# A change to a kernel

A Trainium2 kernel in raw Bass. Each change is traced through the code before it is run; then its result is given, and at the end why.

## The inputs

From the reference program:

~~~python
kernel_name = 'mk_seq_postln_d1_jaxref_r4_b9f589'
~~~

The reference program's inputs, by name, type and shape:

~~~text
L0_attn_x: float32 [4, 1024, 256]
L0_attn_W_in: float32 [1024, 256]
L0_attn_conv_w: float32 [512, 1, 4]
L0_attn_conv_b: float32 [512]
L0_attn_W_x: float32 [33, 512]
L0_attn_W_dt: float32 [512, 1]
L0_attn_b_dt: float32 [512]
L0_attn_A_log: float32 [16]
L0_attn_D: float32 [512]
L0_attn_W_out: float32 [256, 512]
L0_ffn_router_w: float32 [8, 256]
L0_ffn_expert_w1: float32 [8, 1024, 256]
L0_ffn_expert_b1: float32 [8, 1024]
L0_ffn_expert_w2: float32 [8, 256, 1024]
L0_ffn_expert_b2: float32 [8, 256]
~~~

## The kernel

This version passes the check below. Parts that the changes do not touch are left out, as marked.

~~~python
from contextlib import ExitStack
import numpy as np
import concourse.bass as bass
from concourse import mybir
ALU = mybir.AluOpType
ACT = mybir.ActivationFunctionType
AXX = mybir.AxisListType.X
F32 = mybir.dt.float32
I32 = mybir.dt.int32
U32 = mybir.dt.uint32
F32R = mybir.dt.float32r
P = 128
SEQS, SEQ, DIM = 4, 1024, 256
INNER, STATE, TAPS = 512, 16, 4
FF, EXPERTS, TOPK = 1024, 8, 2
TOKENS = SEQS * SEQ
T = 512
BLOCKS = TOKENS // T
HALVES = SEQ // T
KC = DIM // P
EC = INNER // P
TT = T // P
ROW = DIM + 4
REGION = TOKENS + P
SLOTS = TOKENS * TOPK // P + EXPERTS - 1
TRASH = TOKENS * TOPK
EPS = 1e-5
S_RING = 4
P_RING = 3
B_RING = 3
C_RING = 2
C_LAG = 2
DA_RING = 3
PIECES, PW = 16, 256
W_LOADS = 4
W_RING = 3
Y_RING = 4
X_RING = 4
POOL_DBX = [1] * STATE
POOL_HC = [0] * STATE
def hold(eng, held):
    eng.sem_inc(held, 1)
def setup(nc, d, t):
    with ExitStack() as ctx:
        loaded = ctx.enter_context(nc.semaphore("setup_loaded"))
        pool_done = ctx.enter_context(nc.semaphore("setup_pool"))
        exp_done = ctx.enter_context(nc.semaphore("setup_exp"))
        dve_done = ctx.enter_context(nc.semaphore("setup_dve"))
        block = ctx.enter_context(nc.Block())
        loads = [(t.w_in, d.w_in.rearrange("(k p) n -> p k n", p=P)),
                 (t.conv_w, d.conv_w), (t.conv_b, d.conv_b),
                 (t.w_x, d.w_x.rearrange("(c p) n -> p c n", p=P)),
                 (t.w_dt, d.w_dt), (t.dt_col, d.dt_col), (t.b_dt, d.b_dt),
                 (t.neg_a, d.a_log.partition_broadcast(P)),
                 (t.d_col, d.d_skip),
                 (t.w_out, d.w_out.rearrange("(c p) n -> p c n", p=P)),
                 (t.router, d.router.rearrange("(k p) n -> p k n", p=P))]
        @block.sync
        def _(sp):
            for dst, src in loads:
                sp.dma_start(dst[:], src).then_inc(loaded, 16)
        @block.gpsimd
        def _(pool):
            nc.gpsimd.memset(t.ident[:], 0.0).then_inc(pool_done, 1)
            nc.gpsimd.memset(t.before[:], 1.0).then_inc(pool_done, 1)
            nc.gpsimd.memset(t.ones[:], 1.0).then_inc(pool_done, 1)
            nc.gpsimd.memset(t.minus_half[:], -0.5).then_inc(pool_done, 1)
            nc.gpsimd.iota(t.iota_e[:], pattern=[[1, EXPERTS]], base=0, channel_multiplier=0).then_inc(pool_done, 1)
            nc.gpsimd.iota(t.iota_t[:], pattern=[[2 * P, TT]], base=0, channel_multiplier=2).then_inc(pool_done, 1)
            pool.wait_ge(pool_done, 6)
            nc.gpsimd.affine_select(out=t.ident[:], in_=t.ident[:], compare_op=ALU.not_equal, fill=1.0, base=0,
                                    pattern=[[-1, P]], channel_multiplier=1).then_inc(pool_done, 1)
            nc.gpsimd.affine_select(out=t.before[:], in_=t.before[:], compare_op=ALU.is_gt, fill=0.0, base=0,
                                    pattern=[[1, P]], channel_multiplier=-1).then_inc(pool_done, 1)
        @block.scalar
        def _(act):
            act.wait_ge(loaded, 16 * len(loads))
            nc.scalar.activation(t.neg_a[:], t.neg_a[:], ACT.Exp).then_inc(exp_done, 1)
        @block.vector
        def _(dve):
            nc.vector.memset(t.zeros[:], 0.0)
            nc.vector.memset(t.base[:], 0.0)
            dve.wait_ge(pool_done, 8)
            nc.vector.tensor_copy(t.iota_ef[:], t.iota_e[:])
            nc.vector.tensor_copy(t.token2[:], t.iota_t[:])
            dve.wait_ge(exp_done, 1)
            nc.vector.tensor_scalar(t.neg_a[:], t.neg_a[:], -1.0, None, ALU.mult)
            for c in range(EC):
                nc.vector.tensor_scalar(t.diag_d[:, c, :], t.ident[:], t.d_col[:, c:c + 1], None, ALU.mult)
                nc.vector.tensor_scalar(t.w_xdt[:, c, :], t.ones[:], t.dt_col[:, c:c + 1], None, ALU.mult)
            nc.vector.memset(t.xp[:, :, T:T + TAPS - 1], 0.0).then_inc(dve_done, 1)
            dve.wait_ge(dve_done, 1)
def mamba(nc, d, t):
    with ExitStack() as ctx:
        def sb(name, shape, dt=F32):
            return ctx.enter_context(nc.sbuf_tensor(name, shape, dt))
        def ps(name, shape):
            return ctx.enter_context(nc.psum_tensor(name, shape, F32))
        def sem(name):
            return ctx.enter_context(nc.semaphore(name))
        x_t = sb("x_t", [P, 2, KC, T])
        x_tok = sb("x_tok", [P, TT, DIM])
        xc = sb("xc", [P, 2, EC, T])
        dt = sb("dt", [P, 2, EC, T])
        u = sb("u", [P, 2, EC, T])
        ssm = sb("ssm", [2 * STATE, T])
        cut = [0]
        def view(*shape):
            size = int(np.prod(shape))
            at, cut[0] = cut[0], cut[0] + size
            assert cut[0] <= t.arena.shape[1]
            names = "abcd"[:len(shape)]
            return t.arena[:, at:at + size].rearrange(
                f"p ({' '.join(names)}) -> p {' '.join(names)}", **dict(zip(names, shape)))
        scan = view(S_RING, EC, T + 1)
        assert cut[0] >= PIECES * 2 * PW
        prod = view(P_RING, EC, T)
        decay = view(DA_RING, EC, T + 1)
        raw = view(2, PW)
        parts = view(2, 2, PW)
        b_row = view(B_RING, T)
        c_row = view(C_RING, T)
        carry = sb("carry", [P, STATE, EC])
        ys = sb("ys", [P, EC, T])
        xrow = sb("xrow", [P, 2, TT, ROW])
        x1_t = sb("x1_t", [P, TT, KC, P])
        stats = sb("stats", [P, TT, 6])
        mv = sb("mv", [P, TT, 2])
        var = sb("var", [P, 2 * TT])
        rstd = sb("rstd", [P, TT])
        shift = sb("shift", [P, TT])
        logit = sb("logit", [P, TT, EXPERTS])
        ex = sb("ex", [P, TT, EXPERTS])
        mx = sb("mx", [P, TT])
        top = sb("top", [P, TT, 8])
        idx = sb("idx", [P, TT, 8], U32)
        wk = sb("wk", [P, TT, TOPK])
        ek = sb("ek", [P, TT, TOPK])
        onehot = sb("onehot", [P, TT, TOPK, EXPERTS])
        member = sb("member", [P, TT + 1, EXPERTS])
        rank = sb("rank", [P, TT, EXPERTS])
        rk = sb("rk", [P, TT, TOPK])
        pos = sb("pos", [P, 2, TT, TOPK], U32)
        MAX_J = TOKENS // P
        cut[0] = S_RING * EC * (T + 1)
        thresholds_i = view(MAX_J).bitcast(I32)
        slot_i = view(SLOTS).bitcast(I32)
        tail_i = view(EXPERTS).bitcast(I32)
        pad_i = view(1).bitcast(I32)
        thresholds = view(MAX_J)
        over = view(EXPERTS, MAX_J)
        n_slots = view(EXPERTS)
        ends = view(EXPERTS)
        passed = view(SLOTS, EXPERTS)
        slot_start = view(SLOTS)
        slot_valid = view(SLOTS)
        tail_f = view(EXPERTS)
        tail_row = view(ROW)
        assert cut[0] <= (S_RING + P_RING) * EC * T
        y_ps = ps("y_ps", [P, EC, T])
        in_ps = ps("in_ps", [P, 2, T])
        aux_ps = ps("aux_ps", [P, T])
        out_ps = ps("out_ps", [P, 2, DIM])
        xt_loaded = [sem(f"xt_loaded{k}") for k in range(2)]
        xtok_loaded = sem("xtok_loaded")
        inproj_done = sem("inproj_done")
        halo_done = sem("halo_done")
        xp_done = sem("xp_done")
        tap_done = sem("tap_done")
        silu_done = sem("silu_done")
        ssm_ps_done = sem("ssm_ps_done")
        ssm_done = sem("ssm_done")
        bc_stored = sem("bc_stored")
        b_loaded = [sem(f"b_loaded{k}") for k in range(B_RING)]
        c_loaded = [sem(f"c_loaded{k}") for k in range(C_RING)]
        z_done = sem("z_done")
        z_read = sem("z_read")
        ln_done = sem("ln_done")
        dt_done = sem("dt_done")
        u_done = sem("u_done")
        carried_in = sem("carried_in")
        carried_out = sem("carried_out")
        decay_done = sem("decay_done")
        dbx_pool, dbx_dve = sem("dbx_pool"), sem("dbx_dve")
        hc_pool, hc_dve = sem("hc_pool"), sem("hc_dve")
        scan_done = sem("scan_done")
        sum_done = sem("sum_done")
        ys_done = sem("ys_done")
        outproj_done = sem("outproj_done")
        pre_done = sem("pre_done")
        stats_done = sem("stats_done")
        norm_chain = sem("norm_chain")
        rstd_done = sem("rstd_done")
        x1_done = sem("x1_done")
        x1_stored = [sem(f"x1_stored{k}") for k in range(2)]
        turned = sem("turned")
        turned_read = sem("turned_read")
        logit_ps_done = sem("logit_ps_done")
        logit_done = sem("logit_done")
        route = sem("route")
        shifted = sem("shifted")
        place_chain = sem("place_chain")
        ex_done = sem("ex_done")
        member_done = sem("member_done")
        rank_ps_done = sem("rank_ps_done")
        rank_read = sem("rank_read")
        pos_done = sem("pos_done")
        early_sent = [sem(f"early_sent{k}") for k in range(2)]
        late_sent = [sem(f"late_sent{k}") for k in range(2)]
        early_free = sem("early_free")
        late_free = sem("late_free")
        cut_done = sem("cut_done")
        made = sem("made")
        chain = sem("chain")
        tails_known = sem("tails_known")
        tails_stored = sem("tails_stored")
        first_loaded = sem("first_loaded")
        raw_loaded = [sem(f"raw_loaded{k}") for k in range(2)]
        high_done = sem("high_done")
        low_done = sem("low_done")
        parts_stored = [sem(f"parts_stored{k}") for k in range(2)]
        held_sp, held_act, held_dve, held_pool = sem("held_sp"), sem("held_act"), sem("held_dve"), sem("held_pool")
        block = ctx.enter_context(nc.Block())
        n_pd, n_ph = sum(POOL_DBX), sum(POOL_HC)
        def earlier(i, n, k):
            return (i, n - k) if n >= k else (i - 1, n - k + STATE)
        def slot_before(i, n, ring):
            return (i, n - ring) if n >= ring else (i - 1, max(m for m in range(STATE) if m % ring == n))
        def known_past(i):
            return not isinstance(i, int) or i >= 0
        def wait_dbx(eng, i, n):
            if not known_past(i):
                return
            if POOL_DBX[n]:
                eng.wait_ge(dbx_pool, n_pd * i + sum(POOL_DBX[:n + 1]))
            else:
                eng.wait_ge(dbx_dve, (STATE - n_pd) * i + n + 1 - sum(POOL_DBX[:n + 1]))
        def wait_hc(eng, i, n):
            if not known_past(i):
                return
            if POOL_HC[n]:
                eng.wait_ge(hc_pool, n_ph * i + sum(POOL_HC[:n + 1]))
            else:
                eng.wait_ge(hc_dve, (STATE - n_ph) * i + n + 1 - sum(POOL_HC[:n + 1]))
        def wait_past(eng, s, per, i, n):
            if known_past(i):
                eng.wait_ge(s, per * i + n)
        def wait_row(eng, loaded, i, n):
            ring = len(loaded)
            a_block = len(range(n % ring, STATE, ring))
            eng.wait_ge(loaded[n % ring], 16 * a_block * i + 16 * (n // ring + 1))
# ... lines 252 to 263 left out
        def store_tails(eng, experts):
            eng.wait_ge(tails_known, 1)
            for e in experts:
                row = eng.value_load(t.tail_at[0:1, e:e + 1], min_val=0, max_val=EXPERTS * REGION)
                eng.dma_start(d.rows[bass.ds(row, P), :], tail_row[:]).then_inc(tails_stored, 16)
        @block.sync
        def _(sp):
            def step(i, half, scans, front, back, place):
                f, r, fp, rp = i + 1, i - 1, 1 - half, 1 - half
                if front:
                    wait_past(sp, sum_done, STATE, f - 2, KC * EC + 2)
                    hold(sp, held_sp)
                    sp.dma_start(x_t[:, fp], d.x_t[f]).then_inc(xt_loaded[fp], 16)
                if back:
                    wait_past(sp, pre_done, TT, r - 1, TT)
                    hold(sp, held_sp)
                    sp.dma_start(x_tok[:], d.x_tok[r]).then_inc(xtok_loaded, 16)
                def load_b(n):
                    if n == 0:
                        sp.wait_ge(bc_stored, 16 * i + 16)
                        hold(sp, held_sp)
                    wait_dbx(sp, *slot_before(i, n, B_RING))
                    hold(sp, held_sp)
                    sp.dma_start(b_row[:, n % B_RING], d.bc[i, n, :].partition_broadcast(P))\
                        .then_inc(b_loaded[n % B_RING], 16)
                def load_c(i, n):
                    wait_hc(sp, *earlier(i, n, C_RING))
                    hold(sp, held_sp)
                    sp.dma_start(c_row[:, n % C_RING], d.bc[i, STATE + n, :].partition_broadcast(P))\
                        .then_inc(c_loaded[n % C_RING], 16)
                for n in range(STATE):
                    if back and n < C_LAG:
                        load_c(i - 1, n - C_LAG + STATE)
                    if scans:
                        if n >= C_LAG:
                            load_c(i, n - C_LAG)
                        load_b(n)
# ... lines 301 to 351 left out
                def sum_states(n):
                    wait_hc(pe, i, n)
                    if n == 0:
                        wait_past(pe, ys_done, 1, i - 1, 1)
                    for c in range(EC):
                        last = nc.tensor.matmul(y_ps[:, c, :], t.ident[:], prod[:, n % P_RING, c, :],
                                                start=(n == 0), stop=(n == STATE - 1))
                    last.then_inc(sum_done, 1)
# ... lines 360 to 386 left out
                def logits():
                    pe.wait_ge(turned_read, 2 * (i - 2) + 2)
                    for j in range(TT):
                        for k in range(KC):
                            last = nc.tensor.matmul(aux_ps[:, j * EXPERTS:(j + 1) * EXPERTS], x1_t[:, j, k, :],
                                                    t.router[:, k, :], start=(k == 0), stop=(k == KC - 1))
                    last.then_inc(logit_ps_done, 1)
# ... lines 394 to 434 left out
                def halo():
                    wait_past(act, tap_done, (TAPS - 1) * EC, f - 1, (TAPS - 1) * EC)
                    wait_past(act, dt_done, 1, f - 1, 1)
                    src = t.xp[:, :, T:T + TAPS - 1] if fp == 1 else t.zeros[:, :, 0:TAPS - 1]
                    nc.scalar.copy(t.xp[:, :, 0:TAPS - 1], src).then_inc(halo_done, 1)
# ... lines 440 to 448 left out
                def silu():
                    act.wait_ge(tap_done, (TAPS - 1) * EC * (f + 1))
                    nc.scalar.activation(xc[:, fp], xc[:, fp], ACT.Silu).then_inc(silu_done, 1)
                def ssm_out():
                    act.wait_ge(ssm_ps_done, f + 1)
                    wait_past(act, bc_stored, 16, f - 1, 16)
                    nc.scalar.copy(ssm[:], aux_ps[0:2 * STATE, :]).then_inc(ssm_done, 1)
                    act.wait_ge(ssm_done, f + 1)
                    hold(act, held_act)
                    act.dma_start(d.bc[f], ssm[:]).then_inc(bc_stored, 16)
                def normed():
                    act.wait_ge(rstd_done, 2 * (r + 1))
                    for j in range(TT):
                        nc.scalar.activation(xrow[:, 1 - half, j, 0:DIM], xrow[:, 1 - half, j, 0:DIM], ACT.Identity,
                                             bias=shift[:, j:j + 1], scale=rstd[:, j:j + 1]).then_inc(x1_done, 1)
                def store_x1():
                    act.wait_ge(x1_done, TT * r + TT)
                    hold(act, held_act)
                    act.dma_start(d.x1[r], xrow[:, 1 - half, :, 0:DIM]).then_inc(x1_stored[1 - half], 16)
                def z_parts(c):
                    act.wait_ge(z_done, f + 1)
                    if c == 0:
                        wait_past(act, decay_done, STATE, f - 2, STATE)
                    nc.scalar.activation(t.xp[:, c, 0:T], in_ps[:, 0, :], ACT.Abs,
                                         bias=t.b_dt[:, c:c + 1], scale=t.w_dt[:, c:c + 1]).then_inc(z_read, 1)
                    nc.scalar.activation(dt[:, fp, c, :], in_ps[:, 0, :], ACT.Relu,
                                         bias=t.b_dt[:, c:c + 1], scale=t.w_dt[:, c:c + 1]).then_inc(z_read, 1)
                def soft_tail():
                    act.wait_ge(z_read, 2 * EC * (f + 1))
                    nc.scalar.activation(t.xp[:, :, 0:T], t.xp[:, :, 0:T], ACT.Exp, scale=-1.0).then_inc(ln_done, 1)
                    act.wait_ge(ln_done, 2 * f + 1)
                    nc.scalar.activation(t.xp[:, :, 0:T], t.xp[:, :, 0:T], ACT.Ln, bias=t.ones[:, 0:1])\
                        .then_inc(ln_done, 1)
                def carry_in(n):
                    wait_hc(act, *earlier(i, n, S_RING))
                    if par == 1:
                        act.wait_ge(carried_out, STATE * ((i - 1) // 2) + n + 1 if isinstance(i, int)
                                    else 8 * (i - 1) + n + 1)
                    src = carry[:, n, :].unsqueeze(2) if par == 1 else t.zeros[:, :, 0:1]
                    nc.scalar.copy(scan[:, n % S_RING, :, 0:1], src).then_inc(carried_in, 1)
                def carry_out(n):
                    act.wait_ge(scan_done, STATE * i + n + 1)
                    nc.scalar.copy(carry[:, n, :].unsqueeze(2), scan[:, n % S_RING, :, T:T + 1])\
                        .then_inc(carried_out, 1)
                def decays(n):
                    if n == 0:
                        act.wait_ge(dt_done, i + 1)
                    wait_past(act, scan_done, STATE, *[(a, b + 1) for a, b in [slot_before(i, n, DA_RING)]][0])
                    nc.scalar.activation(decay[:, n % DA_RING, :, 1:], dt[:, par], ACT.Exp,
                                         scale=t.neg_a[:, n:n + 1]).then_inc(decay_done, 1)
                def y_silu():
                    act.wait_ge(sum_done, STATE * (r + 1))
                    wait_past(act, outproj_done, 2, r - 1, 2)
                    nc.scalar.activation(ys[:], y_ps[:], ACT.Silu).then_inc(ys_done, 1)
                def turned_out(h):
                    act.wait_ge(turned, 2 * (i - 2) + h + 1)
                    wait_past(act, logit_ps_done, 1, i - 3, 1)
                    nc.scalar.copy(x1_t[:, 2 * h:2 * h + 2].rearrange("p j k q -> p (j k q)"),
                                   in_ps[:, 1, :] if h == 0 else aux_ps[:])\
                        .then_inc(turned_read, 1)
                def router_exp():
                    act.wait_ge(shifted, i - 1)
                    nc.scalar.activation(ex[:], ex[:], ACT.Exp).then_inc(ex_done, 1)
# ... lines 512 to 520 left out
                def high_part(n):
                    act.wait_ge(raw_loaded[n % 2], 8 * PIECES * i + 16 * (n // 2) + 16)
                    if not isinstance(i, int) or PIECES * i + n >= 2:
                        act.wait_ge(parts_stored[n % 2], 8 * PIECES * i + 16 * (n // 2))
                    nc.scalar.copy(parts[:, n % 2, 0].bitcast(F32R), raw[:, n % 2]).then_inc(high_done, 1)
# ... lines 526 to 581 left out
        LINKS = 11
        PLACE_LINKS = 6
        @block.vector
        def _(dve):
            def step(i, half, scans, front, back, place):
# ... lines 587 to 594 left out
                    nc.vector.scalar_tensor_tensor(out=xc[:, fp, c, :], in0=src, scalar=t.conv_w[:, c, col:col + 1],
                                                   in1=xc[:, fp, c, :], op0=ALU.mult, op1=ALU.add)\
                        .then_inc(tap_done, 1)
                def step_sizes():
                    dve.wait_ge(ln_done, 2 * f + 2)
                    nc.vector.tensor_tensor(dt[:, fp], dt[:, fp], t.xp[:, :, 0:T], ALU.add).then_inc(dt_done, 1)
                    dve.wait_ge(dt_done, f + 1)
                    wait_dbx(dve, f - 2, STATE - 1)
                    nc.vector.tensor_tensor(u[:, fp], dt[:, fp], xc[:, fp], ALU.mult).then_inc(u_done, 1)
                def dbx(n):
                    wait_row(dve, b_loaded, i, n)
                    dve.wait_ge(carried_in, STATE * i + n + 1)
                    dve.wait_ge(u_done, i + 1)
                    nc.vector.tensor_tensor(scan[:, n % S_RING, :, 1:], u[:, par],
                                            b_row[:, n % B_RING:n % B_RING + 1, :].broadcast_to([P, EC, T]), ALU.mult)\
                        .then_inc(dbx_dve, 1)
                def hc(n):
                    wait_row(dve, c_loaded, i, n)
                    dve.wait_ge(scan_done, STATE * i + n + 1)
                    wait_past(dve, sum_done, STATE, *[(a, b + 1) for a, b in [slot_before(i, n, P_RING)]][0])
                    nc.vector.tensor_tensor(prod[:, n % P_RING], scan[:, n % S_RING, :, 1:],
                                            c_row[:, n % C_RING:n % C_RING + 1, :].broadcast_to([P, EC, T]), ALU.mult)\
                        .then_inc(hc_dve, 1)
                def recurrence(n):
                    dve.wait_ge(decay_done, STATE * i + n + 1)
                    dve.wait_ge(carried_in, STATE * i + n + 1)
                    wait_dbx(dve, i, n)
                    line = scan[:, n % S_RING].rearrange("p c t -> p (c t)")
                    nc.vector.tensor_tensor_scan(line, decay[:, n % DA_RING].rearrange("p c t -> p (c t)"), line,
                                                 0.0, ALU.mult, ALU.add).then_inc(scan_done, 1)
                def residual(j):
                    dve.wait_ge(outproj_done, 2 * r + j // 2 + 1)
                    if j == 0:
                        dve.wait_ge(xtok_loaded, 16 * (r + 1))
                        dve.wait_ge(x1_stored[rp], 8 * (r - rp) + 16)
                        dve.wait_ge(early_free, r + 1)
                    if j == 2:
                        dve.wait_ge(late_free, r + 1)
                    nc.vector.tensor_tensor(xrow[:, rp, j, 0:DIM], out_ps[:, j % 2, :], x_tok[:, j, :], ALU.add)\
                        .then_inc(pre_done, 1)
                def moments(j):
                    dve.wait_ge(pre_done, TT * r + j + 1)
                    nc.vector.bn_stats(stats[:, j, :], xrow[:, rp, j, 0:DIM]).then_inc(stats_done, 1)
                def variance():
                    dve.wait_ge(stats_done, TT * (r + 1))
                    wait_past(dve, x1_done, TT, r - 1, TT)
                    hold(dve, held_dve)
                    for j in range(TT):
                        last = nc.vector.bn_aggr(mv[:, j, :], stats[:, j, :])
                    last.then_inc(norm_chain, 1)
                    dve.wait_ge(norm_chain, 2 * r + 1)
                    nc.vector.tensor_scalar(var[:, TT:], mv[:, :, 0], -1.0, None, ALU.mult)
                    nc.vector.tensor_scalar(var[:, 0:TT], mv[:, :, 1], EPS, None, ALU.add).then_inc(norm_chain, 1)
                links, placed = [0], [0]
                def link(ins):
                    links[0] += 1
                    ins.then_inc(route, 1)
                    dve.wait_ge(route, LINKS * (i - 2) + links[0])
                def place_link(ins):
                    placed[0] += 1
                    ins.then_inc(place_chain, 1)
                    dve.wait_ge(place_chain, PLACE_LINKS * (i - 2) + placed[0])
                def router_shift():
                    dve.wait_ge(logit_ps_done, i - 1)
                    nc.vector.tensor_copy(logit[:].rearrange("p j e -> p (j e)"),
                                          aux_ps[:, 0:TT * EXPERTS]).then_inc(logit_done, 1)
                    dve.wait_ge(logit_done, i - 1)
                    link(nc.vector.tensor_reduce(mx[:], logit[:], AXX, ALU.max))
                    nc.vector.tensor_tensor(ex[:], logit[:], mx[:].unsqueeze(2).broadcast_to([P, TT, EXPERTS]),
                                            ALU.subtract).then_inc(shifted, 1)
                def router_top():
                    dve.wait_ge(ex_done, i - 1)
                    link(nc.vector.tensor_reduce(mx[:], ex[:], AXX, ALU.add))
                    link(nc.vector.reciprocal(mx[:], mx[:]))
                    link(nc.vector.tensor_tensor(ex[:], ex[:], mx[:].unsqueeze(2).broadcast_to([P, TT, EXPERTS]),
                                                 ALU.mult))
                    hold(dve, held_dve)
                    for j in range(TT):
                        last = nc.vector.max(top[:, j, :], ex[:, j, :])
                    link(last)
                    hold(dve, held_dve)
                    for j in range(TT):
                        last = nc.vector.max_index(idx[:, j, :], top[:, j, :], ex[:, j, :])
                    link(last)
                    link(nc.vector.scalar_tensor_tensor(out=mx[:], in0=top[:, :, 0], scalar=1e-9, in1=top[:, :, 1],
                                                        op0=ALU.add, op1=ALU.add))
                    link(nc.vector.reciprocal(mx[:], mx[:]))
                    link(nc.vector.tensor_tensor(wk[:], top[:, :, 0:TOPK],
                                                 mx[:].unsqueeze(2).broadcast_to([P, TT, TOPK]), ALU.mult))
                    link(nc.vector.tensor_copy(ek[:], idx[:, :, 0:TOPK]))
                    link(nc.vector.tensor_tensor(
                        onehot[:].rearrange("p j k e -> p (j k) e"),
                        t.iota_ef[:].unsqueeze(1).broadcast_to([P, TT * TOPK, EXPERTS]),
                        ek[:].rearrange("p j k -> p (j k)").unsqueeze(2).broadcast_to([P, TT * TOPK, EXPERTS]),
                        ALU.is_equal))
                    nc.vector.tensor_tensor(member[:, 0:TT], onehot[:, :, 0, :], onehot[:, :, 1, :], ALU.add)\
                        .then_inc(member_done, 1)
                    assert links[0] == LINKS, links
                def router_place():
                    dve.wait_ge(rank_ps_done, i - 1)
                    place_link(nc.vector.tensor_tensor(rank[:], out_ps[:, 0, 0:TT * EXPERTS].rearrange("p (j e) -> p j e",
                                                                                                e=EXPERTS),
                                                 t.base[:].unsqueeze(1).broadcast_to([P, TT, EXPERTS]), ALU.add))
                    nc.vector.tensor_tensor(t.base[:], t.base[:], out_ps[:, 0, TT * EXPERTS:(TT + 1) * EXPERTS],
                                            ALU.add).then_inc(rank_read, 1)
                    for k in range(TOPK):
                        place_link(nc.vector.tensor_tensor(onehot[:, :, k, :], onehot[:, :, k, :], rank[:], ALU.mult))
                    place_link(nc.vector.tensor_reduce(rk[:], onehot[:], AXX, ALU.add))
                    place_link(nc.vector.scalar_tensor_tensor(out=rk[:], in0=ek[:], scalar=float(REGION), in1=rk[:],
                                                        op0=ALU.mult, op1=ALU.add))
                    nc.vector.tensor_copy(pos[:, par], rk[:])
                    nc.vector.tensor_copy(xrow[:, par, :, DIM:DIM + 2], wk[:, :, 0:1].broadcast_to([P, TT, 2]))
                    nc.vector.tensor_copy(xrow[:, par, :, DIM + 2], wk[:, :, 1])
                    dve.wait_ge(rank_read, i - 1)
                    place_link(nc.vector.tensor_copy(xrow[:, par, :, DIM + 3], t.token2[:]))
                    nc.vector.tensor_copy(xrow[:, par, :, DIM + 1], ek[:, :, 0])
                    nc.vector.tensor_scalar(t.token2[:], t.token2[:], float(TOPK * T), None, ALU.add)\
                        .then_inc(pos_done, 1)
                    dve.wait_ge(pos_done, i - 1)
                    assert placed[0] == PLACE_LINKS, placed
                for n in range(STATE):
                    if scans:
                        if not POOL_DBX[n]:
                            dbx(n)
                        recurrence(n)
                        if n >= 1 and not POOL_HC[n - 1]:
                            hc(n - 1)
                    if place and n == 3:
                        router_shift()
                    if front:
                        if 4 <= n <= 7:
                            for k in range(1, TAPS):
                                tap(n - 4, k)
                    if back and (n == 5 or n == 9):
                        for j in range(2) if n == 5 else range(2, TT):
                            residual(j)
                        for j in range(2) if n == 5 else range(2, TT):
                            moments(j)
                    if place and n == 8:
                        router_top()
                    if back:
                        if n == 10:
                            variance()
                    if place and n == 13:
                        router_place()
                    if front and n == 14:
                        step_sizes()
                if scans and not POOL_HC[STATE - 1]:
                    hc(STATE - 1)
            def tables():
                links = [0]
                def link(ins):
                    links[0] += 1
                    ins.then_inc(chain, 1)
                    dve.wait_ge(chain, links[0])
                dve.wait_ge(made, 4)
                dve.wait_ge(sum_done, STATE * BLOCKS)
                link(nc.vector.tensor_copy(tail_f[:], tail_i[:]))
                link(nc.vector.memset(tail_row[:], 0.0))
                link(nc.vector.memset(tail_row[:, DIM + 1:DIM + 2], -1.0))
                link(nc.vector.tensor_copy(tail_row[:, DIM + 3:DIM + 4], pad_i[:]))
                link(nc.vector.tensor_tensor(tail_f[:], tail_f[:], t.base[:], ALU.add))
                nc.vector.tensor_copy(t.tail_at[:], tail_f[:]).then_inc(tails_known, 1)
                link(nc.vector.tensor_copy(thresholds[:], thresholds_i[:]))
                link(nc.vector.tensor_copy(t.slot_f[:], slot_i[:]))
                link(nc.vector.tensor_tensor(over[:], t.base[:].unsqueeze(2).broadcast_to([P, EXPERTS, MAX_J]),
                                             thresholds[:].unsqueeze(1).broadcast_to([P, EXPERTS, MAX_J]), ALU.is_gt))
                link(nc.vector.tensor_reduce(n_slots[:], over[:], AXX, ALU.add))
                link(nc.vector.tensor_tensor_scan(ends[:], t.ones[:, 0:EXPERTS], n_slots[:], 0.0, ALU.mult, ALU.add))
                link(nc.vector.tensor_tensor(passed[:], t.slot_f[:].unsqueeze(2).broadcast_to([P, SLOTS, EXPERTS]),
                                             ends[:].unsqueeze(1).broadcast_to([P, SLOTS, EXPERTS]), ALU.is_ge))
                link(nc.vector.tensor_reduce(t.slot_e[:], passed[:], AXX, ALU.add))
                link(nc.vector.tensor_tensor(passed[:], passed[:],
                                             n_slots[:].unsqueeze(1).broadcast_to([P, SLOTS, EXPERTS]), ALU.mult))
                link(nc.vector.tensor_reduce(slot_start[:], passed[:], AXX, ALU.add))
                link(nc.vector.tensor_scalar(slot_valid[:], t.slot_e[:], float(EXPERTS), None, ALU.is_lt))
                link(nc.vector.tensor_tensor(slot_start[:], t.slot_f[:], slot_start[:], ALU.subtract))
                link(nc.vector.tensor_scalar(slot_start[:], slot_start[:], float(P), None, ALU.mult))
                link(nc.vector.scalar_tensor_tensor(out=slot_start[:], in0=t.slot_e[:], scalar=float(REGION),
                                                    in1=slot_start[:], op0=ALU.mult, op1=ALU.add))
                link(nc.vector.tensor_tensor(slot_start[:], slot_start[:], slot_valid[:], ALU.mult))
                link(nc.vector.tensor_scalar(t.slot_e[:], t.slot_e[:], float(EXPERTS - 1), None, ALU.min))
                link(nc.vector.tensor_scalar(slot_valid[:], slot_valid[:], -float(EXPERTS * REGION),
                                             float(EXPERTS * REGION), ALU.mult, ALU.add))
                link(nc.vector.tensor_tensor(slot_start[:], slot_start[:], slot_valid[:], ALU.add))
                link(nc.vector.tensor_scalar(t.slot_f[:], t.slot_f[:], float(P), None, ALU.mult))
                link(nc.vector.tensor_copy(t.slot_ei[:], t.slot_e[:]))
                link(nc.vector.tensor_scalar(t.ends_i[:], ends[:], 1.0, None, ALU.add))
                link(nc.vector.tensor_copy(t.slot_row[:], slot_start[:]))
            nc.vector.memset(member[:, TT, :], 0.0)
            for k in range(DA_RING):
                nc.vector.memset(decay[:, k, :, 0:1], 0.0).then_inc(cut_done, 1)
            dve.wait_ge(cut_done, DA_RING)
            steps(dve, step)
            tables()
        @block.gpsimd
        def _(pool):
            def step(i, half, scans, front, back, place):
                f, r, par, rp = i + 1, i - 1, half, 1 - half
                def dbx(n):
                    if n == 0:
                        pool.wait_ge(u_done, i + 1)
                    wait_row(pool, b_loaded, i, n)
                    pool.wait_ge(carried_in, STATE * i + n + 1)
                    nc.gpsimd.tensor_tensor(scan[:, n % S_RING, :, 1:], u[:, par],
                                            b_row[:, n % B_RING:n % B_RING + 1, :].broadcast_to([P, EC, T]), ALU.mult)\
                        .then_inc(dbx_pool, 1)
                def hc(n):
                    wait_row(pool, c_loaded, i, n)
                    pool.wait_ge(scan_done, STATE * i + n + 1)
                    wait_past(pool, sum_done, STATE, *[(a, b + 1) for a, b in [slot_before(i, n, P_RING)]][0])
                    nc.gpsimd.tensor_tensor(prod[:, n % P_RING], scan[:, n % S_RING, :, 1:],
                                            c_row[:, n % C_RING:n % C_RING + 1, :].broadcast_to([P, EC, T]), ALU.mult)\
                        .then_inc(hc_pool, 1)
                def rstds():
                    pool.wait_ge(norm_chain, 2 * r + 2)
                    nc.gpsimd.tensor_tensor(rstd[:], var[:, 0:TT], t.minus_half[:], ALU.pow).then_inc(rstd_done, 1)
                    pool.wait_ge(rstd_done, 2 * r + 1)
                    nc.gpsimd.tensor_tensor(shift[:], var[:, TT:], rstd[:], ALU.mult).then_inc(rstd_done, 1)
                def low_part(a, n):
                    pool.wait_ge(high_done, PIECES * a + n + 1)
                    nc.gpsimd.tensor_tensor(parts[:, n % 2, 1].bitcast(F32R), raw[:, n % 2], parts[:, n % 2, 0],
                                            ALU.subtract).then_inc(low_done, 1)
                def send_rows(b, k, j):
                    if j == 0:
                        pool.wait_ge(pos_done, b + 1)
                        pool.wait_ge(x1_done, TT * (b + 1))
                        hold(pool, held_pool)
                    for c in range(TOPK):
                        pool.indirect_dma_start(
                            out=d.rows, out_offset=bass.IndirectOffsetOnAxis(ap=pos[:, k, j, c:c + 1], axis=0),
                            in_=xrow[:, k, j, :], in_offset=None)\
                            .then_inc((early_sent if j < TT // 2 else late_sent)[k], 16)
                def sent(sems, free):
                    pool.wait_ge(sems[rp], 4 * TT * TOPK * (i - 3 - rp) + 8 * TT * TOPK)
                    pool.sem_inc(free, 1)
                if isinstance(i, int) and i == BLOCKS + 1:
                    pool.wait_ge(sum_done, STATE * BLOCKS)
                    for out, pattern, base, channel in ((thresholds_i, [[P, MAX_J]], 0, 0), (slot_i, [[1, SLOTS]], 0, 0),
                                                        (tail_i, [[REGION, EXPERTS]], 0, 0), (pad_i, [[0, 1]], TRASH - 1, 1)):
                        nc.gpsimd.iota(out, pattern=pattern, base=base, channel_multiplier=channel).then_inc(made, 1)
                for n in range(STATE):
                    if scans:
                        if POOL_DBX[n]:
                            dbx(n)
                        if n >= 1 and POOL_HC[n - 1]:
                            hc(n - 1)
                    if (scans and n >= 1) or (n == 0 and back):
                        low_part(*earlier(i, n, 1))
                    if not isinstance(i, int) or i >= 3:
                        if n == 2:
                            sent(early_sent, early_free)
                        if n == 5:
                            send_rows(i - 3, rp, 2)
                        if n == 6:
                            send_rows(i - 3, rp, 3)
                        if n == 7:
                            sent(late_sent, late_free)
                    if back and n == 12:
                        rstds()
                    if place and n >= 14:
                        send_rows(i - 2, par, n - 14)
                if scans and POOL_HC[STATE - 1]:
                    hc(STATE - 1)
            pool.sem_inc(early_free, 2)
            pool.sem_inc(late_free, 2)
            steps(pool, step)
            for j in range(2, TT):
                for c in range(TOPK):
                    pool.indirect_dma_start(
                        out=d.rows, out_offset=bass.IndirectOffsetOnAxis(ap=pos[:, 1, j, c:c + 1], axis=0),
                        in_=xrow[:, 1, j, :], in_offset=None).then_inc(late_sent[1], 16)
            for k in range(2):
                pool.wait_ge(early_sent[k], 8 * TT * TOPK * BLOCKS // 2)
                pool.wait_ge(late_sent[k], 8 * TT * TOPK * BLOCKS // 2)
def experts(nc, d, t):
    with ExitStack() as ctx:
        def sb(name, shape, dt=F32):
            return ctx.enter_context(nc.sbuf_tensor(name, shape, dt))
        def ps(name, shape):
            return ctx.enter_context(nc.psum_tensor(name, shape, F32))
        def sem(name):
            return ctx.enter_context(nc.semaphore(name))
        b1 = sb("b1", [P, EXPERTS, FF])
        b2 = sb("b2", [P, EXPERTS, DIM])
        FC = FF // P
        tags = sb("tags", [P, Y_RING, 6])
        dest = sb("dest", [P, Y_RING], U32)
        xg = sb("xg", [P, X_RING, ROW])
        xg_t = sb("xg_t", [P, 2, 2, KC, P], F32R)
        h = sb("h", [P, FF])
        h_t = sb("h_t", [P, FC, P])
        h_parts = sb("h_parts", [P, 2, FC, P], F32R)
        y = sb("y", [P, Y_RING, DIM])
        xt_ps = ps("xt_ps", [P, T])
        h_ps = ps("h_ps", [P, 2, T])
        ht_ps = ps("ht_ps", [P, FC, P])
        y_ps2 = ps("y_ps2", [P, 2, T])
        w_r = t.w.bitcast(F32R)
        w_loaded = [sem(f"w_loaded{e}") for e in range(EXPERTS)]
        w_ready = sem("w_ready")
        x_loaded = [sem(f"x_loaded{k}") for k in range(X_RING)]
        xt_done = sem("xt_done")
        x_high = sem("x_high")
        x_low = sem("x_low")
        h_ps_done = sem("h_ps_done")
        h_done = sem("h_done")
        ht_ps_done = sem("ht_ps_done")
        gelu_done = sem("gelu_done")
        h_high = sem("h_high")
        h_low = sem("h_low")
        y_ps_done = sem("y_ps_done")
        y_biased = sem("y_biased")
        y_done = sem("y_done")
        tag_chain = sem("tag_chain")
        y_sent = [sem(f"y_sent{k}") for k in range(Y_RING)]
        y_free = sem("y_free")
        x1_loaded = sem("x1_loaded")
        held_sp, held_pool = sem("held_sp2"), sem("held_pool2")
        block = ctx.enter_context(nc.Block())
        HALF = FF // 2
        PRODUCTS = ((0, 0), (0, 1), (1, 0))
        def wait_x(eng, s, k):
            eng.wait_ge(x_loaded[k], (16 // X_RING) * (s - k) + 16)
        @block.sync
        def _(sp):
            def load_expert(e):
                sp.dma_start(b1[:, e], d.b1[e].partition_broadcast(P)).then_inc(w_loaded[e], 16)
                sp.dma_start(b2[:, e], d.b2[e].partition_broadcast(P)).then_inc(w_loaded[e], 16)
                loads = W_LOADS if e > 0 else 0
                for m in range(loads):
                    lo, hi = m * PIECES // W_LOADS, (m + 1) * PIECES // W_LOADS
                    sp.wait_ge(w_loaded[e], 16 * (m + 2))
                    sp.dma_start(t.w[:, e % W_RING, lo:hi].rearrange("p q h n -> p q (h n)"),
                                 d.parts[e, lo:hi].rearrange("q p h n -> p q (h n)")).then_inc(w_loaded[e], 16)
                sp.wait_ge(w_loaded[e], 16 * (loads + 2))
                sp.sem_inc(w_ready, 1)
            load_expert(0)
            for k in range(X_RING):
                sp.wait_ge(x_loaded[k], 16)
            for e in range(1, W_RING):
                load_expert(e)
            for b in range(BLOCKS):
                sp.dma_start(t.x1[:, b], d.x1[b]).then_inc(x1_loaded, 16)
                sp.wait_ge(x1_loaded, 16 * (b + 1))
            for e in range(W_RING, EXPERTS):
                end = sp.value_load(t.ends_i[0:1, e - W_RING:e - W_RING + 1], min_val=1, max_val=SLOTS + 1)
                sp.wait_ge(y_ps_done, end)
                hold(sp, held_sp)
                load_expert(e)
        @block.gpsimd
        def _(pool):
            pool.sem_inc(y_free, Y_RING)
            def load_x(s, k):
                if not isinstance(s, int) or s >= X_RING:
                    pool.wait_ge(xt_done, s - (X_RING - 1))
                    pool.wait_ge(tag_chain, 4 * (s - X_RING) + 4)
                    hold(pool, held_pool)
                row = pool.value_load(t.slot_row[0:1, bass.ds(s, 1)], min_val=0, max_val=EXPERTS * REGION)
                pool.dma_start(xg[:, k], d.rows[bass.ds(row, P), :]).then_inc(x_loaded[k], 16)
            for s in range(X_RING):
                load_x(s, s)
            def send(s, k):
                if not isinstance(s, int) or s >= Y_RING:
                    pool.wait_ge(y_sent[k], (16 // Y_RING) * (s - k))
                    pool.sem_inc(y_free, 1)
                pool.wait_ge(y_done, s + 1)
                hold(pool, held_pool)
                pool.indirect_dma_start(out=d.y, out_offset=bass.IndirectOffsetOnAxis(ap=dest[:, k:k + 1], axis=0),
                                        in_=y[:, k, :], in_offset=None).then_inc(y_sent[k], 16)
            for s in range(X_RING):
                send(s, s % Y_RING)
                load_x(s + X_RING, s)
            with nc.Fori(1, SLOTS // X_RING - 1, engines=(pool.engine,), hint_back_edge=True) as q:
                for m in range(X_RING):
                    send(X_RING * q + m, m % Y_RING)
                    load_x(X_RING * q + (m + X_RING), m)
            for s in range(X_RING * (SLOTS // X_RING - 1), SLOTS):
                send(s, s % Y_RING)
                if s + X_RING < SLOTS:
                    load_x(s + X_RING, s % X_RING)
            for k in range(Y_RING):
                pool.wait_ge(y_sent[k], 16 * len(range(k, SLOTS, Y_RING)))
        @block.scalar
        def _(act):
            def read_xt(s, k):
                act.wait_ge(xt_done, s + 1)
                if not isinstance(s, int) or s >= 2:
                    act.wait_ge(h_ps_done, 2 * (s - 1))
                nc.scalar.copy(xg_t[:, k, 0].rearrange("p k q -> p (k q)"), xt_ps[:, 0:KC * P]).then_inc(x_high, 1)
            def gelu(s):
                for g in range(2):
                    act.wait_ge(ht_ps_done, 2 * s + g + 1)
                    if g == 0 and (not isinstance(s, int) or s >= 1):
                        act.wait_ge(y_ps_done, s + 1)
                    lo, hi = g * FC // 2, (g + 1) * FC // 2
                    nc.scalar.activation(h_t[:, lo:hi, :], ht_ps[:, lo:hi, :], ACT.Gelu).then_inc(gelu_done, 1)
                    act.wait_ge(gelu_done, 2 * s + g + 1)
                    nc.scalar.copy(h_parts[:, 0, lo:hi, :], h_t[:, lo:hi, :]).then_inc(h_high, 1)
            read_xt(0, 0)
            read_xt(1, 1)
# ... lines 996 to 1008 left out
            def turn_x(s, k):
                wait_x(pe, s, k)
                if not isinstance(s, int) or s >= 1:
                    pe.wait_ge(x_low, s)
                for c in range(KC):
                    last = nc.tensor.transpose(xt_ps[:, c * P:(c + 1) * P], xg[:, k, c * P:(c + 1) * P], t.ident[:])
                last.then_inc(xt_done, 1)
            def expert_of(s):
                return pe.value_load(t.slot_ei[0:1, bass.ds(s, 1)], min_val=0, max_val=EXPERTS - 1)
# ... lines 1018 to 1035 left out
            def turn_h(s):
                for g in range(2):
                    pe.wait_ge(h_done, 2 * s + g + 1)
                    if not isinstance(s, int) or s >= 1:
                        pe.wait_ge(gelu_done, 2 * s - 1 + g)
                    for j in range(g * FC // 2, (g + 1) * FC // 2):
                        last = nc.tensor.transpose(ht_ps[:, j, :], h[:, j * P:(j + 1) * P], t.ident[:])
                    last.then_inc(ht_ps_done, 1)
# ... lines 1044 to 1099 left out
            def expert_of(s):
                return dve.value_load(t.slot_ei[0:1, bass.ds(s, 1)], min_val=0, max_val=EXPERTS - 1)
            def bias_h(s, e):
                for g in range(2):
                    dve.wait_ge(h_ps_done, 2 * s + g + 1)
                    if not isinstance(s, int) or s >= 1:
                        dve.wait_ge(ht_ps_done, 2 * s - 1 + g)
                    nc.vector.tensor_tensor(h[:, g * HALF:(g + 1) * HALF], h_ps[:, g, :],
                                            b1[:, bass.ds(e, 1), g * HALF:(g + 1) * HALF].squeeze(1),
                                            ALU.add).then_inc(h_done, 1)
            def x_rest(s, k):
                dve.wait_ge(x_high, s + 1)
                nc.vector.tensor_tensor(xg_t[:, k, 1].rearrange("p k q -> p (k q)"), xt_ps[:, 0:KC * P],
                                        xg_t[:, k, 0].rearrange("p k q -> p (k q)").bitcast(F32), ALU.subtract)\
                    .then_inc(x_low, 1)
            def h_rest(s):
                for g in range(2):
                    dve.wait_ge(h_high, 2 * s + g + 1)
                    lo, hi = g * FC // 2, (g + 1) * FC // 2
                    nc.vector.tensor_tensor(h_parts[:, 1, lo:hi, :], h_t[:, lo:hi, :],
                                            h_parts[:, 0, lo:hi, :].bitcast(F32), ALU.subtract).then_inc(h_low, 1)
            def bias_y(s, k, e):
                dve.wait_ge(y_ps_done, s + 2)
                nc.vector.tensor_tensor(y[:, k, :], y_ps2[:, k % 2, 0:DIM], b2[:, bass.ds(e, 1), :].squeeze(1),
                                        ALU.add).then_inc(y_biased, 1)
                dve.wait_ge(y_biased, s + 2)
                dve.wait_ge(tag_chain, 4 * s + 4)
                nc.vector.tensor_scalar(y[:, k, :], y[:, k, :], tags[:, k, 3:4], None, ALU.mult)\
                    .then_inc(y_done, 1)
# ... lines 1129 to 1150 left out
def combine(nc, d, t):
    with ExitStack() as ctx:
        G = 2
        N = TOKENS // P // G
        B = 8
        ye = ctx.enter_context(nc.sbuf_tensor("c_y", [P, B, G, TOPK, DIM], F32))
        o = ctx.enter_context(nc.sbuf_tensor("c_o", [P, B, G, DIM], F32))
        stats = ctx.enter_context(nc.sbuf_tensor("c_stats", [P, G, 6], F32))
        mv = ctx.enter_context(nc.sbuf_tensor("c_mv", [P, G, 2], F32))
        var = ctx.enter_context(nc.sbuf_tensor("c_var", [P, B, 2, G], F32))
        rstd = ctx.enter_context(nc.sbuf_tensor("c_rstd", [P, B, 2, G], F32))
        sem = lambda name: ctx.enter_context(nc.semaphore(name))
# ... lines 1163 to 1172 left out
        def _(sp):
            for m in range(N):
                if m >= B:
                    sp.wait_ge(added, m - B + 1)
                sp.dma_start(ye[:, m % B], y_v[:, G * m:G * m + G]).then_inc(loaded[m % B], 16)
        @block.gpsimd
        def _(pool):
            def add(m):
                pool.wait_ge(loaded[m % B], 16 * (m // B + 1))
                if m >= B:
                    pool.wait_ge(stored[m % B], 16 * (m // B))
                nc.gpsimd.tensor_tensor(o[:, m % B], ye[:, m % B, :, 0, :], ye[:, m % B, :, 1, :], ALU.add)\
                    .then_inc(added, 1)
            def rstds(m):
                b = m % B
                pool.wait_ge(chain, 5 * m + 5)
                nc.gpsimd.tensor_tensor(rstd[:, b, 0], var[:, b, 0], t.minus_half[:, 0:G], ALU.pow)\
                    .then_inc(rstd_done, 1)
                pool.wait_ge(rstd_done, 2 * m + 1)
                nc.gpsimd.tensor_tensor(rstd[:, b, 1], var[:, b, 1], rstd[:, b, 0], ALU.mult)\
                    .then_inc(rstd_done, 1)
# ... lines 1194 to 1204 left out
                def link(ins):
                    links[0] += 1
                    ins.then_inc(chain, 1)
                    dve.wait_ge(chain, links[0])
# ... lines 1209 to 1235 left out
def build(nc, d):
    assert EXPERTS == BLOCKS and PIECES == STATE and PW == DIM
    d.bc = nc.dram_tensor("bc_rows", [BLOCKS, 2 * STATE, T], F32, kind="Internal").ap()
    d.parts = nc.dram_tensor("weight_parts", [EXPERTS, PIECES, P, 2, PW], F32, kind="Internal").ap()
    d.x1 = nc.dram_tensor("x1_rows", [BLOCKS, P, TT, DIM], F32, kind="Internal").ap()
    d.rows = nc.dram_tensor("expert_rows", [EXPERTS * REGION + P, ROW], F32, kind="Internal").ap()
    d.y = nc.dram_tensor("expert_out", [TRASH + SLOTS * P, DIM], F32, kind="Internal").ap()
    t = Names()
    with ExitStack() as ctx:
        def sb(name, shape, dt=F32):
            return ctx.enter_context(nc.sbuf_tensor(name, shape, dt))
        t.ident = sb("ident", [P, P])
        t.before = sb("before", [P, P])
# ... lines 1249 to 1265 left out
        with ExitStack() as phase:
            def sb(name, shape, dt=F32):
                return phase.enter_context(nc.sbuf_tensor(name, shape, dt))
# ... lines 1269 to 1285 left out
        t.x1 = ctx.enter_context(nc.sbuf_tensor("x1", [P, BLOCKS, TT, DIM], F32))
        experts(nc, d, t)
        combine(nc, d, t)
def kernel(L0_attn_x, L0_attn_W_in, L0_attn_conv_w, L0_attn_conv_b, L0_attn_W_x, L0_attn_W_dt, L0_attn_b_dt,
# ... lines 1290 to 1293 left out
    def lay(a):
        return np.ascontiguousarray(a)
    def columns(a):
        return lay(a.reshape(EC, P, -1).transpose(1, 0, 2))
# ... lines 1298 to 1323 left out
    d.x_t = nc.dram_tensor("in_x_t", arrays["in_x_t"].shape, F32, kind="ExternalInput").ap()
    d.x_tok = nc.dram_tensor("in_x_tok", arrays["in_x_tok"].shape, F32, kind="ExternalInput").ap()
    d.w_in = nc.dram_tensor("in_w_in", arrays["in_w_in"].shape, F32, kind="ExternalInput").ap()
    d.conv_w = nc.dram_tensor("in_conv_w", arrays["in_conv_w"].shape, F32, kind="ExternalInput").ap()
    d.conv_b = nc.dram_tensor("in_conv_b", arrays["in_conv_b"].shape, F32, kind="ExternalInput").ap()
    d.w_x = nc.dram_tensor("in_w_x", arrays["in_w_x"].shape, F32, kind="ExternalInput").ap()
    d.w_dt = nc.dram_tensor("in_w_dt", arrays["in_w_dt"].shape, F32, kind="ExternalInput").ap()
    d.dt_col = nc.dram_tensor("in_dt_col", arrays["in_dt_col"].shape, F32, kind="ExternalInput").ap()
    d.b_dt = nc.dram_tensor("in_b_dt", arrays["in_b_dt"].shape, F32, kind="ExternalInput").ap()
    d.a_log = nc.dram_tensor("in_a_log", arrays["in_a_log"].shape, F32, kind="ExternalInput").ap()
    d.d_skip = nc.dram_tensor("in_d_skip", arrays["in_d_skip"].shape, F32, kind="ExternalInput").ap()
    d.w_out = nc.dram_tensor("in_w_out", arrays["in_w_out"].shape, F32, kind="ExternalInput").ap()
    d.router = nc.dram_tensor("in_router", arrays["in_router"].shape, F32, kind="ExternalInput").ap()
    d.pieces = nc.dram_tensor("in_pieces", arrays["in_pieces"].shape, F32, kind="ExternalInput").ap()
    d.b1 = nc.dram_tensor("in_b1", arrays["in_b1"].shape, F32, kind="ExternalInput").ap()
    d.b2 = nc.dram_tensor("in_b2", arrays["in_b2"].shape, F32, kind="ExternalInput").ap()
    d.out = nc.dram_tensor("out_0", (TOKENS, DIM), F32, kind="ExternalOutput").ap()
# ... lines 1341 to 1344 left out
~~~

## The check

Each version is built for the chip and then run in the instruction-level simulator with its race detector on. The run must end, and the outputs must be finite and agree with the reference within bounds. A version can fail by a data race, a semaphore race, a deadlock, NaN or inf, wrong values, a read of memory that it has not written, or a refusal by the build. The simulator fills memory that was never written with NaN and refuses most reads of bytes that still belong to an earlier tile.

## Change 1, to the kernel above

~~~diff
--- before.py
+++ after.py
@@ -36,7 +36,7 @@
 W_RING = 3
 Y_RING = 4
 X_RING = 4
-POOL_DBX = [1] * STATE
+POOL_DBX = [0] + [1] * (STATE - 1)
 POOL_HC = [0] * STATE
 def hold(eng, held):
     eng.sem_inc(held, 1)
@@ -792,7 +792,7 @@
             def step(i, half, scans, front, back, place):
                 f, r, par, rp = i + 1, i - 1, half, 1 - half
                 def dbx(n):
-                    if n == 0:
+                    if n == POOL_DBX.index(1):
                         pool.wait_ge(u_done, i + 1)
                     wait_row(pool, b_loaded, i, n)
                     pool.wait_ge(carried_in, STATE * i + n + 1)
~~~

### Trace

1. The hunks.
   - Hunk 1: `POOL_DBX` goes from sixteen ones to `[0] + [1] * 15`. State 0's product into `scan[:, 0, :, 1:]` moves from GpSimd to VectorE. `n_pd` becomes 15, and the counts on `dbx_pool` and `dbx_dve` change.
   - Hunk 2: Pool's `u_done` wait moves from n=0 to n=`POOL_DBX.index(1)`=1.

2. Do the counts match? Pool increments `dbx_pool` 15 times a block and DVE increments `dbx_dve` once. In `wait_dbx`, n=0 waits `dbx_dve` for (16-15)·i+0+1-0 = i+1. For n≥1 it waits `dbx_pool` for 15i+n. Block 0: n=0 gives 1, n=1 gives 1, n=15 gives 15. Block 3: 4, 46, 60. Block 7: 8, 106, 120. Each value is exactly the increment of that product, so the helper closes this for integer and symbolic i alike.

3. Is Pool's first read of `u` still guarded? At n=0 Pool skips `dbx`, since `if POOL_DBX[n]:` is false. At n=1, `if n == POOL_DBX.index(1)` runs `pool.wait_ge(u_done, i + 1)` ahead of the product. Between them only `low_part` can run, which reads `raw` and `parts` after its own `high_done` wait. The guard therefore moved with its first reader.

4. Is the new DVE product ordered after its inputs? `dbx(0)` on DVE has `wait_row(dve, b_loaded, i, n)`, `carried_in` at 16i+1 and `u_done` at i+1. `b_loaded[0]` serves states 0,3,6,9,12,15, six a block, so the wait is 96i+16: 16, 304 at block 3, 688 at block 7. `u` was written by DVE itself, but the explicit `u_done` wait supplies the completion that the Trainium skill's VectorE page requires for a same-engine read-after-write.

5. Can the write to scan slot 0 strike an older reader? The last user is state 12 of block i-1. `carry_in(0)` waits `wait_hc` for (i-1,12) before its copy increments `carried_in`. `hc(12)` itself waited `scan_done`. The ACT `carry_out(12)` precedes on ACT as far as the printed lines show; ACT's call order lies in omitted lines. DVE's guards are the same three that Pool's product has. Column 0 stays ACT's, and the product writes only `1:`.

6. Is the scan ordered after the product? `recurrence(0)` calls `wait_dbx(dve, i, 0)`, hence `dbx_dve` at i+1, a real completion wait between two DVE instructions. No stale read follows.

7. Can the row or `u` be overwritten too soon?
   - `load_b(3)` reuses `b_row` slot 0 and uses `slot_before(i,3,3)`=(i,0), so SP waits `dbx_dve` at i+1.
   - `load_b(0)`, `load_b(1)` and `load_b(2)` wait on states 15, 13 and 14 of block i-1: `dbx_pool` at 15i, 15i-2 and 15i-1.
   - `step_sizes` waits `wait_dbx(dve, f - 2, 15)`, which covers Pool's readers. DVE's own reader of that parity, state 0 of block f-2, was completed through `recurrence(0)`'s `dbx_dve` wait, a block earlier on the same queue. The slot is free.
   - On `b_loaded[0]`, state 3's increments cannot begin until DVE has passed its state 0 wait, so no two loads feed that wait at once.

8. Could DVE now block itself? At the start of block i DVE waits for `b_loaded` state 0 and `carried_in(i,0)`. The row needs `bc_stored` at 16i+16, whose chain starts from the previous step's front work, and `dbx_pool` of (i-1,15). Before that, SP does `load_c(i-1,14)`, waiting on `hc(i-1,12)`. The preceding DVE instruction `hc(i-1,15)` needs `load_c(i-1,15)`, issued at SP's n=1 after `load_b(0)`, and it waits only on `hc(i-1,13)`. `load_b(0)` needs no DVE work of block i. Pool's `dbx(1)` needs `carried_in(i,1)`, tied to `hc(i-1,13)`. `load_b(3)` needs `dbx(0)`, which stands after `hc(i-1,15)` and waits on neither. No cycle appears; ACT's order and `steps` are not printed.

9. Operand legality: the DVE `tensor_tensor` has two SBUF inputs, both starting at partition 0, so the different-quadrant hang of the Trainium skill's VectorE page has no instance. The broadcast row has the shape `hc` uses on DVE. All is fp32; sharing the read port with GpSimd costs time only.

10. Does anything lose a wait on Pool progress? `recurrence(0)` no longer learns of Pool, but `variance` has `x1_done`, which follows `rstd_done`; `residual` has `early_free` and `late_free`. These close `var` and `xrow` directly.

11. Weighing: no fault found. The riskiest new access is DVE's write of `scan[:, 0, :, 1:]` with its reuse of `b_row` slot 0, closed by `carried_in` and by `wait_dbx` choosing `dbx_dve`. The forecast is a pass.

Verdict before the run: it passes the check (chance of passing: 93 in 100).

### Result

The version passed the check.

## Why change 1 passed

A near version failed with a data race:

~~~text
RaceCondition: Single-core race (core 0)
READ(u) without proper synchronization with prior op WRITE(u) which is DVE instruction #32, but this READ is only synchronized with DVE instructions through #31.
Prior Instruction I-4510 : DVE TensorTensor wait:S[dt_done]>=1 out=[dt.float32@u_set:[[4096, 128], [1, 2048]]] in=[dt.float32@dt_set:[[4096, 128], [1, 2048]], dt.float32@xc_set:[[4096, 128], [1, 2048]]] op=AluOpType.mult  update:S[u_done]++1
[cut]
~~~

From that version to this one:

~~~diff
--- before.py
+++ after.py
@@ -793,5 +793,5 @@
                 f, r, par, rp = i + 1, i - 1, half, 1 - half
                 def dbx(n):
-                    if n == 0:
+                    if n == POOL_DBX.index(1):
                         pool.wait_ge(u_done, i + 1)
                     wait_row(pool, b_loaded, i, n)
~~~

State 0's product moved from GpSimd to VectorE, so Pool's first product of a block became state 1. The place that could most easily break was Pool's wait on `u`. The wait sits inside Pool's `dbx(n)`, which runs only `if POOL_DBX[n]:`; with `POOL_DBX[0]` at 0, a test of `n == 0` is never true there. The line `if n == POOL_DBX.index(1):` puts `pool.wait_ge(u_done, i + 1)` in front of Pool's first product, n=1.

The near version kept `if n == 0:`, so Pool had no `u_done` wait at all. Its message reports a READ of `u` not synchronized with the DVE `TensorTensor` that multiplies `dt` by `xc` and updates `u_done`: the reader knew DVE only through #31, the writer is #32. That is the second instruction in `step_sizes`, the product that follows the add into `dt`. The printed part does not name the reading instruction; Pool's `dbx` at n=1 is likely, as the two versions differ only in that test. DVE's own `dbx` carries its own `u_done` wait.

The other rule is in the code: `wait_dbx` picks `dbx_dve` for state 0 and `dbx_pool` for the rest, with counts taken from `POOL_DBX`, so each consumer waits for the right product.

On a chip. No chip run of this version is shown, and a pass in the simulator leaves that open.

The trace in hindsight. Step 3 decided it: the `u_done` wait moved with Pool's first reader. Recounted: `dbx_dve` at i+1; `dbx_pool` 1 to 15 in block 0 and 46 to 60 in block 3; `b_loaded[0]` at 16, 304 and 688. All agree with `wait_dbx` and `wait_row`.

Step 5 rests partly on ACT's call order, and step 8 on that and on `steps`, both left out; the pass settles those doubts for the simulator's run. Step 7's claim that state 0's reader is completed through `recurrence(0)` is borne out by `wait_dbx(dve, i, n)` in that function.

To carry over. When one iteration of a loop moves to another engine, check whether a wait guarded by a fixed first index still runs on the engine that kept the rest, and whether every consumer's semaphore choice and count follow the move.
